# A change to a kernel

A Trainium2 kernel in Tile for eight cores. Each change is traced through the code before it is run; then its result is given, and at the end why.

## The inputs

From the reference program:

~~~python
kernel_name = 'mk_adaln_d2_jaxref_r8_7e34f6'
~~~

The reference program's inputs, by name, type and shape, before any split over the cores:

~~~text
L0_attn_x: bfloat16 [8, 256, 128]
L0_attn_W_qkv: bfloat16 [128, 384]
L0_attn_b_qkv: bfloat16 [384]
L0_attn_W_out: bfloat16 [128, 128]
L0_attn_b_out: bfloat16 [128]
L0_ffn_Wfc_s: bfloat16 [128, 512]
L0_ffn_bfc_s: bfloat16 [512]
L0_ffn_Wproj_s: bfloat16 [512, 128]
L0_ffn_bproj_s: bfloat16 [128]
L0_ffn_Wr: bfloat16 [128, 8]
L0_ffn_Wfc: bfloat16 [8, 128, 512]
L0_ffn_bfc: bfloat16 [8, 512]
L0_ffn_Wproj: bfloat16 [8, 512, 128]
L0_ffn_bproj: bfloat16 [8, 128]
L0_c: bfloat16 [8, 128]
L0_wmod: bfloat16 [128, 768]
L1_attn_w_q: bfloat16 [16, 64, 128]
L1_attn_w_k: bfloat16 [16, 64, 128]
L1_attn_w_v: bfloat16 [16, 64, 128]
L1_attn_w_o: bfloat16 [128, 1024]
L1_ffn_gate_w: bfloat16 [128, 16]
L1_ffn_gate_b: bfloat16 [16]
L1_ffn_shared_wg: bfloat16 [128, 64]
L1_ffn_shared_wu: bfloat16 [128, 64]
L1_ffn_shared_wd: bfloat16 [64, 128]
L1_ffn_experts_wg: bfloat16 [16, 128, 64]
L1_ffn_experts_wu: bfloat16 [16, 128, 64]
L1_ffn_experts_wd: bfloat16 [16, 64, 128]
L1_c: bfloat16 [8, 128]
L1_wmod: bfloat16 [128, 768]
~~~

## The kernel

This version passes the check below.

~~~python
from concourse import mybir
import concourse.bass as bass
from concourse.masks import make_causal_mask
P = 128
BF = mybir.dt.bfloat16
F32 = mybir.dt.float32
AF = mybir.ActivationFunctionType
OP = mybir.AluOpType
X = mybir.AxisListType.X
EPS = 1e-5
NEG = -1e30
def input_shard_spec():
    b = ("core_a", "core_b", "hbm")
    return {"L0_attn_x": (b, None, None), "L0_c": (b, None), "L1_c": (b, None)}
def bc(ap, axis, n):
    shape = list(ap.shape)
    return ap.unsqueeze(axis).broadcast_to(shape[:axis] + [n] + shape[axis:])
class Net:
    def __init__(self, tc, ins, outs):
        self.tc, self.nc, self.ins, self.outs = tc, tc.nc, ins, outs
    def sb(self, name, shape, dt=BF):
        return self.wp.tile(shape, dt, name=name)
    def load_weights(self):
        nc, i, sb = self.nc, self.ins, self.sb
        q0, q1, q2 = nc.sync, nc.scalar, nc.gpsimd
        self.x_in = sb("x_in", [P, 2, P])
        q0.dma_start(out=self.x_in[:], in_=i["L0_attn_x"][0].rearrange("(t p) d -> p t d", p=P))
        self.c = sb("c", [P, 2])
        q1.dma_start(out=self.c[:, 0:1], in_=i["L0_c"][:].rearrange("o d -> d o"), allow_slow_non_contiguous=True)
        self.wmod = [sb("wmod0", [P, 768]), sb("wmod1", [P, 768])]
        q0.dma_start(out=self.wmod[0][:], in_=i["L0_wmod"][:, :])
        self.Wqkv = sb("Wqkv", [P, 384])
        q1.dma_start(out=self.Wqkv[:], in_=i["L0_attn_W_qkv"][:, :])
        self.bqk = sb("bqk", [P, 2])
        q0.dma_start(out=self.bqk[:], in_=i["L0_attn_b_qkv"][0:256].rearrange("(c p) -> p c", p=P), allow_slow_non_contiguous=True)
        self.bv = sb("bv", [1, P])
        q1.dma_start(out=self.bv[:], in_=i["L0_attn_b_qkv"][256:384].unsqueeze(0))
        q1.dma_start(out=self.c[:, 1:2], in_=i["L1_c"][:].rearrange("o d -> d o"), allow_slow_non_contiguous=True)
        self.Wout = sb("Wout", [P, P])
        q1.dma_start(out=self.Wout[:], in_=i["L0_attn_W_out"][:, :])
        self.bout = sb("bout", [1, P])
        q1.dma_start(out=self.bout[:], in_=i["L0_attn_b_out"][:].unsqueeze(0))
        self.Wr = sb("Wr", [P, 8])
        q0.dma_start(out=self.Wr[:], in_=i["L0_ffn_Wr"][:, :])
        self.Wfc = sb("Wfc", [P, 9, 512])
        self.Wpr = sb("Wpr", [P, 9, 4, P])
        self.bfc = sb("bfc", [4, 9, P])
        self.bpr = sb("bpr", [9, P])
        q0.dma_start(out=self.bfc[:, 0:8, :], in_=i["L0_ffn_bfc"][:].rearrange("e (c p) -> c e p", p=P))
        q0.dma_start(out=self.bfc[:, 8, :], in_=i["L0_ffn_bfc_s"][:].rearrange("(c p) -> c p", p=P))
        q0.dma_start(out=self.bpr[0:8, :], in_=i["L0_ffn_bproj"][:, :])
        q0.dma_start(out=self.bpr[8:9, :], in_=i["L0_ffn_bproj_s"][:].unsqueeze(0))
        q0.dma_start(out=self.Wfc[:, 8, :], in_=i["L0_ffn_Wfc_s"][:, :])
        q0.dma_start(out=self.Wpr[:, 8, :, :], in_=i["L0_ffn_Wproj_s"][:].rearrange("(c p) d -> p c d", p=P))
        for e in range(0, 8, 4):
            q0.dma_start(out=self.Wfc[:, e:e + 4, :], in_=i["L0_ffn_Wfc"][e:e + 4].rearrange("e p f -> p e f"))
            q0.dma_start(out=self.Wpr[:, e:e + 4, :, :], in_=i["L0_ffn_Wproj"][e:e + 4].rearrange("e (c p) d -> p e c d", p=P))
        self.wq = sb("wq", [P, 8, P])
        self.wk = sb("wk", [P, 8, P])
        self.wv = sb("wv", [P, 8, P])
        self.wo = sb("wo", [P, 1024])
        for t, nm in ((self.wq, "w_q"), (self.wk, "w_k"), (self.wv, "w_v")):
            q2.dma_start(out=t[:], in_=i["L1_attn_" + nm].rearrange("h q d -> (h q) d").rearrange("(c p) d -> p c d", p=P))
        q2.dma_start(out=self.wo[:], in_=i["L1_attn_w_o"][:, :])
        q0.dma_start(out=self.wmod[1][:], in_=i["L1_wmod"][:, :])
        self.gw = sb("gw", [P, 16])
        self.gbias = sb("gbias", [1, 16])
        q0.dma_start(out=self.gw[:], in_=i["L1_ffn_gate_w"][:, :])
        q0.dma_start(out=self.gbias[:], in_=i["L1_ffn_gate_b"][:].unsqueeze(0))
        self.wg = sb("wg", [P, 17, 64])
        self.wu = sb("wu", [P, 17, 64])
        self.wd = sb("wd", [P, 9, P])
        q0.dma_start(out=self.wg[:, 0:16, :], in_=i["L1_ffn_experts_wg"][:].rearrange("e d f -> d e f"))
        q0.dma_start(out=self.wu[:, 0:16, :], in_=i["L1_ffn_experts_wu"][:].rearrange("e d f -> d e f"))
        q0.dma_start(out=self.wd[:, 0:8, :], in_=i["L1_ffn_experts_wd"][:].rearrange("e f d -> (e f) d").rearrange("(c p) d -> p c d", p=P))
        q0.dma_start(out=self.wg[:, 16, :], in_=i["L1_ffn_shared_wg"][:, :])
        q0.dma_start(out=self.wu[:, 16, :], in_=i["L1_ffn_shared_wu"][:, :])
        q0.dma_start(out=self.wd[0:64, 8, :], in_=i["L1_ffn_shared_wd"][:, :])
    def consts(self):
        nc, sb = self.nc, self.sb
        self.I = sb("ident", [P, P])
        nc.gpsimd.memset(self.I[:], 1.0)
        nc.gpsimd.affine_select(out=self.I[:], in_=self.I[:], compare_op=OP.is_equal, fill=0.0, base=0, pattern=[[-1, P]], channel_multiplier=1)
        self.mask = sb("cmask", [P, P])
        make_causal_mask(nc, self.mask[:], NEG)
        self.hmask = sb("hmask", [P, 16, P])
        nc.gpsimd.memset(self.hmask[:], 1.0)
        nc.gpsimd.affine_select(out=self.hmask[:], in_=self.hmask[:], compare_op=OP.is_ge, fill=0.0, base=0, pattern=[[-8, 16], [0, P]], channel_multiplier=1)
        nc.gpsimd.affine_select(out=self.hmask[:], in_=self.hmask[:], compare_op=OP.is_ge, fill=0.0, base=7, pattern=[[8, 16], [0, P]], channel_multiplier=-1)
        self.E4 = sb("E4", [4, 4, P])
        nc.gpsimd.memset(self.E4[:], 1.0)
        nc.gpsimd.affine_select(out=self.E4[:], in_=self.E4[:], compare_op=OP.is_equal, fill=0.0, base=0, pattern=[[-1, 4], [0, P]], channel_multiplier=1)
        self.mhalf = sb("mhalf", [P, 1], F32)
        nc.gpsimd.memset(self.mhalf[:], -0.5)
        self.ones = sb("ones_row", [1, P])
        nc.gpsimd.memset(self.ones[:], 1.0)
        self.R = sb("recips", [P, 4, 16], F32)
        self.Va0 = [sb("Va0_%d" % t, [P, 16, 9]) for t in range(2)]
        self.Va1 = [sb("Va1_%d" % t, [P, 16, 65]) for t in range(2)]
        for t in range(2):
            nc.gpsimd.memset(self.Va0[t][:, :, 8:9], 1.0)
            nc.gpsimd.memset(self.Va1[t][:, :, 64:65], 1.0)
    def modulation(self, l):
        nc = self.nc
        c, w = self.c[:, l:l + 1], self.wmod[l]
        th = self.sb("mod_th%d" % l, [P, 1], F32)
        nc.scalar.activation(th[:], c, AF.Tanh, scale=0.5)
        s2 = self.sb("mod_s%d" % l, [P, 1], F32)
        nc.vector.scalar_tensor_tensor(s2[:], th[:], 1.0, c, OP.add, OP.mult)
        sc = self.sb("mod_sc%d" % l, [P, 1])
        nc.vector.tensor_scalar(sc[:], s2[:], 0.5, None, OP.mult)
        scb = self.sb("mod_scb%d" % l, [P, P])
        nc.vector.tensor_copy(scb[:], sc[:].broadcast_to([P, P]))
        pc = self.ps_sm()
        for k, j in enumerate((0, 1, 3, 4)):
            nc.tensor.matmul(pc[:, k:k + 1], lhsT=w[:, j * P:(j + 1) * P], rhs=sc[:], start=True, stop=True)
        col = self.sb("mod_col%d" % l, [P, 4], F32)
        nc.vector.tensor_copy(col[:, 0:4:2], pc[:, 0:4:2])
        nc.vector.tensor_scalar(col[:, 1:4:2], pc[:, 1:4:2], 1.0, None, OP.add)
        pr = self.ps_sm()
        nc.tensor.matmul(pr[:, 0:P], lhsT=scb[:], rhs=w[:, 2 * P:3 * P], start=True, stop=True)
        nc.tensor.matmul(pr[:, P:2 * P], lhsT=scb[:], rhs=w[:, 5 * P:6 * P], start=True, stop=True)
        mag = self.sb("mod_mag%d" % l, [P, 256], F32)
        neg = self.sb("mod_neg%d" % l, [P, 256], F32)
        nc.vector.tensor_scalar(neg[:], pr[:, 0:256], -1.0, 0.25, OP.mult, OP.max)
        nc.vector.scalar_tensor_tensor(mag[:], pr[:, 0:256], 0.25, neg[:], OP.max, OP.max)
        sg = self.sb("mod_sg%d" % l, [P, 256], F32)
        nc.vector.tensor_scalar(sg[:], pr[:, 0:256], 0.0, 2.0, OP.is_ge, OP.mult)
        g = self.sb("mod_g%d" % l, [P, 256], F32)
        nc.vector.scalar_tensor_tensor(g[:], sg[:], -1.0, mag[:], OP.add, OP.mult)
        return col, g
    def ps_sm(self, dt=F32, shape=None):
        return self.psm.tile(shape or [P, 512], dt, name="ps_sm", tag="sm")
    def ps_big(self, shape=None, dt=F32):
        return self.pbig.tile(shape or [P, 1024], dt, name="ps_big", tag="big")
    def wk_(self, name, shape, dt=BF):
        return self.work.tile(shape, dt, name=name)
    def prep_l1(self):
        nc = self.nc
        self.A = self.sb("A", [P, 16, P])
        for c in range(2):
            big = self.ps_big([P, 2, 4, P])
            for k in range(4):
                pair = 4 * c + k
                for par in range(2):
                    s = slice(64 * par, 64 * par + 64)
                    nc.tensor.matmul(big[:, par, k, :], lhsT=self.wq[s, pair, :], rhs=self.wk[s, pair, :], start=True, stop=True)
            dst = self.A[:].rearrange("p (c k r) d -> p c r k d", c=2, r=2)[:, c]
            for par in range(2):
                nc.vector.tensor_copy(dst[:, par], big[:, par])
        self.WvT = self.sb("WvT", [P, 8, P])
        pv = self.ps_sm(BF, [P, 8, P])
        for k in range(8):
            nc.tensor.transpose(pv[:, k, :], self.wv[:, k, :], self.I[:])
        nc.vector.tensor_copy(self.WvT[:], pv[:])
    def prep_wo(self):
        nc = self.nc
        self.WoT = self.sb("WoT", [P, 8, P])
        po = self.ps_sm(BF, [P, 8, P])
        for k in range(8):
            nc.tensor.transpose(po[:, k, :], self.wo[:, k * P:(k + 1) * P], self.I[:])
        ga = self.g1[:, 0:P]
        nc.vector.tensor_tensor(self.WoT[:], po[:], bc(ga, 1, 8), OP.mult)
    def ln(self, x, col, k):
        nc = self.nc
        st = self.wk_("ln_st", [P, 6], F32)
        nc.vector.bn_stats(st[:], x)
        mv = self.wk_("ln_mv", [P, 2], F32)
        nc.vector.bn_aggr(mv[:], st[:])
        rs = self.wk_("ln_rs", [P, 1], F32)
        ve = self.wk_("ln_ve", [P, 1], F32)
        nc.vector.tensor_scalar(ve[:], mv[:, 1:2], EPS, None, OP.add)
        nc.gpsimd.tensor_tensor(rs[:], ve[:], self.mhalf[:], OP.pow)
        xn = self.wk_("ln_xn", [P, P])
        nc.vector.tensor_scalar(xn[:], x, mv[:, 0:1], rs[:], OP.subtract, OP.mult)
        pt = self.ps_sm(BF, [P, P])
        nc.tensor.transpose(pt[:], xn[:], self.I[:])
        hT = self.wk_("hT", [P, P])
        nc.vector.tensor_scalar(hT[:], pt[:], col[:, 2 * k + 1:2 * k + 2], col[:, 2 * k:2 * k + 1], OP.mult, OP.add)
        return hT
    def scores(self, lk, Qm, t, kts, scale):
        nc = self.nc
        out = {}
        for kt in kts:
            PT = self.wk_("PT%d" % kt, [P, 16, P])
            for c in range(2):
                big = self.ps_big([P, 2, 4, P])
                for b in range(2):
                    h0 = 8 * c + 4 * b
                    nc.tensor.matmul(big[:, b], lhsT=lk[kt], rhs=Qm[:, h0:h0 + 4, :], start=True, stop=kt != t)
                    if kt == t:
                        nc.tensor.matmul(big[:, b], lhsT=self.mask[:], rhs=bc(self.I[:], 1, 4), start=False, stop=True)
                nc.scalar.activation(PT[:, 8 * c:8 * c + 8, :], big[:].rearrange("p a b q -> p (a b) q"), AF.Exp, scale=scale)
            out[kt] = PT
        return out
    def attn0(self, t, x):
        nc = self.nc
        hT = self.ln(x, self.col0, 0)
        pq = self.ps_sm(F32, [P, 3, P])
        nc.tensor.matmul(pq[:, 0], lhsT=self.Wqkv[:, 0:P], rhs=hT[:], start=True, stop=True)
        nc.tensor.matmul(pq[:, 1], lhsT=self.Wqkv[:, P:2 * P], rhs=hT[:], start=True, stop=True)
        nc.tensor.matmul(pq[:, 2], lhsT=hT[:], rhs=self.Wqkv[:, 2 * P:3 * P], start=True, stop=False)
        nc.tensor.matmul(pq[:, 2], lhsT=self.ones[:], rhs=self.bv[:], start=False, stop=True)
        qT = self.wk_("qT", [P, P])
        nc.scalar.activation(qT[:], pq[:, 0], AF.Identity, bias=self.bqk[:, 0:1])
        kT = self.wk_("kT", [P, P])
        nc.scalar.activation(kT[:], pq[:, 1], AF.Identity, bias=self.bqk[:, 1:2])
        nc.vector.tensor_copy(self.Va0[t][:, :, 0:8], pq[:, 2].rearrange("p (h e) -> p h e", h=16))
        self.kT0[t] = kT
        Qm = self.wk_("Qm", [P, 16, P])
        nc.vector.tensor_tensor(Qm[:], self.hmask[:], bc(qT[:], 1, 16), OP.mult)
        PT = self.scores([k[:] for k in self.kT0[:t + 1]], Qm, t, range(t + 1), 8.0 ** -0.5)
        po = self.ps_sm(F32, [P, 16, 9])
        for h in range(16):
            for kt in range(t + 1):
                nc.tensor.matmul(po[:, h, :], lhsT=PT[kt][:, h, :], rhs=self.Va0[kt][:, h, :], start=kt == 0, stop=kt == t)
        r = self.R[:, t, :]
        nc.vector.reciprocal(r, po[:, :, 8])
        On = self.wk_("On0", [P, 16, 8])
        nc.vector.tensor_tensor(On[:], po[:, :, 0:8], bc(r, 2, 8), OP.mult)
        pt = self.ps_sm(BF, [P, P])
        nc.tensor.transpose(pt[:], On[:].rearrange("p h e -> p (h e)"), self.I[:])
        OT = self.wk_("OT0", [P, P])
        nc.vector.tensor_copy(OT[:], pt[:])
        py = self.ps_sm(F32, [P, P])
        nc.tensor.matmul(py[:], lhsT=self.ones[:], rhs=self.boutg[:], start=True, stop=False)
        nc.tensor.matmul(py[:], lhsT=OT[:], rhs=self.Woutg[:], start=False, stop=True)
        x1 = self.wk_("x1", [P, P], F32)
        nc.vector.tensor_tensor(x1[:], py[:], x, OP.add)
        return x1
    def moe0(self, t, x1):
        nc = self.nc
        hT = self.ln(x1[:], self.col0, 1)
        pl = self.ps_sm(F32, [P, 8])
        nc.tensor.matmul(pl[:], lhsT=hT[:], rhs=self.Wr[:], start=True, stop=True)
        lg = self.wk_("lg0", [P, 8], F32)
        nc.vector.tensor_copy(lg[:], pl[:])
        m8 = self.wk_("m8", [P, 8], F32)
        nc.vector.max(m8[:], lg[:])
        d = self.wk_("gd", [P, 1], F32)
        nc.vector.tensor_tensor(d[:], m8[:, 0:1], m8[:, 1:2], OP.subtract)
        th = self.wk_("gth", [P, 1], F32)
        nc.scalar.activation(th[:], d[:], AF.Tanh, scale=0.5)
        ch = self.wk_("gch", [P, 1], F32)
        nc.vector.tensor_scalar(ch[:], th[:], -0.5, 0.5, OP.mult, OP.add)
        u = self.wk_("gu", [P, 8], F32)
        nc.vector.tensor_scalar(u[:], lg[:], m8[:, 1:2], ch[:], OP.is_ge, OP.mult)
        v = self.wk_("gv", [P, 8], F32)
        nc.vector.tensor_scalar(v[:], lg[:], m8[:, 0:1], th[:], OP.is_ge, OP.mult)
        gate = self.wk_("gate", [P, 8], F32)
        nc.vector.tensor_tensor(gate[:], u[:], v[:], OP.add)
        gb9 = self.wk_("gate9", [P, 9])
        nc.vector.tensor_copy(gb9[:, 0:8], gate[:])
        nc.gpsimd.memset(gb9[:, 8:9], 1.0)
        pg = self.ps_sm(BF, [9, P])
        nc.tensor.transpose(pg[:], gb9[:], self.I[:])
        gT = self.wk_("gT", [9, P])
        nc.vector.tensor_copy(gT[:], pg[:])
        acc = None
        for grp in ((8, 0), (1, 2), (3, 4), (5, 6), (7,)):
            n = len(grp)
            big = self.ps_big([P, 2, 4, P])
            for b, e in enumerate(grp):
                nc.tensor.matmul(big[:, b], lhsT=self.bfc[:, e, :], rhs=self.E4[:], start=True, stop=False)
                for c in range(4):
                    nc.tensor.matmul(big[:, b, c, :], lhsT=self.Wfc[:, e, c * P:(c + 1) * P], rhs=hT[:], start=False, stop=c == 3)
            G = self.wk_("G", [P, 2, 4, P])
            nc.scalar.activation(G[:, 0:n], big[:, 0:n], AF.Gelu_apprx_tanh)
            py = self.ps_sm(F32, [P, 2, P])
            for b, e in enumerate(grp):
                if e == 8:
                    nc.tensor.matmul(py[:, b], lhsT=gT[:], rhs=self.bpr[:], start=True, stop=False)
                for c in range(4):
                    nc.tensor.matmul(py[:, b], lhsT=G[:, b, c, :], rhs=self.Wpr[:, e, c, :], start=c == 0 and e != 8, stop=c == 3)
            for b, e in enumerate(grp):
                a2 = self.wk_("acc", [P, P], F32)
                if e == 8:
                    nc.vector.tensor_copy(a2[:], py[:, b])
                else:
                    nc.vector.scalar_tensor_tensor(a2[:], py[:, b], gate[:, e:e + 1], acc[:], OP.mult, OP.add)
                acc = a2
        z = self.wk_("z", [P, P], F32)
        nc.vector.tensor_tensor(z[:], acc[:], self.g0[:, P:2 * P], OP.mult)
        x2 = self.wk_("x2", [P, P], F32)
        nc.vector.tensor_tensor(x2[:], z[:], x1[:], OP.add)
        return x2
    def attn1(self, t, x2):
        nc = self.nc
        hT = self.ln(x2[:], self.col1, 0)
        h3 = self.wk_("h3_%d" % t, [P, P])
        nc.vector.tensor_copy(h3[:], hT[:])
        self.h3[t] = h3
        QA = self.wk_("QA", [P, 16, P])
        for c in range(2):
            big = self.ps_big([P, 8, P])
            for k in range(8):
                nc.tensor.matmul(big[:, k, :], lhsT=self.A[:, 8 * c + k, :], rhs=h3[:], start=True, stop=True)
            if c == 0:
                nc.scalar.copy(QA[:, 0:8, :], big[:])
            else:
                nc.vector.tensor_copy(QA[:, 8:16, :], big[:])
        big = self.ps_big([P, 16, 64])
        WvT = self.WvT[:].rearrange("p c d -> p (c d)")
        bigf = big[:].rearrange("p h e -> p (h e)")
        for b in range(2):
            nc.tensor.matmul(bigf[:, 512 * b:512 * b + 512], lhsT=h3[:], rhs=WvT[:, 512 * b:512 * b + 512], start=True, stop=True)
        nc.vector.tensor_copy(self.Va1[t][:, :, 0:64], big[:])
        PT = self.scores([k[:] for k in self.h3[:t + 1]], QA, t, range(t + 1), 0.125)
        On = self.wk_("On1", [P, 16, 64])
        for h0, h1 in ((0, 6), (6, 12), (12, 16)):
            po = self.ps_sm(F32, [P, 6, 65])
            for h in range(h0, h1):
                for kt in range(t + 1):
                    nc.tensor.matmul(po[:, h - h0, :], lhsT=PT[kt][:, h, :], rhs=self.Va1[kt][:, h, :], start=kt == 0, stop=kt == t)
            r = self.R[:, 2 + t, h0:h1]
            nc.vector.reciprocal(r, po[:, 0:h1 - h0, 64])
            nc.vector.tensor_tensor(On[:, h0:h1], po[:, 0:h1 - h0, 0:64], bc(r, 2, 64), OP.mult)
        pt = self.ps_sm(BF, [P, 8, P])
        Onf = On[:].rearrange("p h e -> p (h e)")
        for k in range(8):
            nc.tensor.transpose(pt[:, k, :], Onf[:, k * P:(k + 1) * P], self.I[:])
        OT = self.wk_("OT1", [P, 8, P])
        nc.vector.tensor_copy(OT[:], pt[:])
        py = self.ps_sm(F32, [P, P])
        for k in range(8):
            nc.tensor.matmul(py[:], lhsT=OT[:, k, :], rhs=self.WoT[:, k, :], start=k == 0, stop=k == 7)
        x3 = self.wk_("x3", [P, P], F32)
        nc.vector.tensor_tensor(x3[:], py[:], x2[:], OP.add)
        return x3
    def ffn1(self, t, x3):
        nc = self.nc
        hT = self.ln(x3[:], self.col1, 1)
        pl = self.ps_sm(F32, [P, 16])
        nc.tensor.matmul(pl[:], lhsT=hT[:], rhs=self.gw[:], start=True, stop=False)
        nc.tensor.matmul(pl[:], lhsT=self.ones[:], rhs=self.gbias[:], start=False, stop=True)
        lg = self.wk_("lg1", [P, 16], F32)
        nc.vector.tensor_copy(lg[:], pl[:])
        m8 = self.wk_("m8", [P, 8], F32)
        nc.vector.max(m8[:], lg[:])
        ex = self.wk_("sgx", [P, 16], F32)
        nc.scalar.activation(ex[:], lg[:], AF.Exp, scale=-1.0)
        e1 = self.wk_("sge", [P, 16], F32)
        nc.vector.tensor_scalar(e1[:], ex[:], 1.0, None, OP.add)
        sg = self.wk_("sgs", [P, 16], F32)
        nc.vector.reciprocal(sg[:], e1[:])
        gm = self.wk_("gm", [P, 16], F32)
        gs = self.wk_("gs", [P, 1], F32)
        nc.vector.scalar_tensor_tensor(gm[:], lg[:], m8[:, 1:2], sg[:], OP.is_ge, OP.mult, accum_out=gs[:])
        gr = self.wk_("gr", [P, 1], F32)
        nc.vector.reciprocal(gr[:], gs[:])
        gate = self.wk_("gate16", [P, 16, 64])
        nc.vector.tensor_scalar(gate[:], bc(gm[:], 2, 64), gr[:], 0.5, OP.mult, OP.mult)
        gatef = gate[:].rearrange("p e f -> p (e f)")
        bg = self.ps_big([P, 8, P])
        bu = self.ps_big([P, 8, P])
        wgf = self.wg[:].rearrange("p e f -> p (e f)")
        wuf = self.wu[:].rearrange("p e f -> p (e f)")
        psh = self.ps_sm(F32, [64, 2, P])
        for k in range(8):
            nc.tensor.matmul(bg[:, k, :], lhsT=wgf[:, k * P:(k + 1) * P], rhs=hT[:], start=True, stop=True)
        nc.tensor.matmul(psh[:, 0], lhsT=self.wg[:, 16, :], rhs=hT[:], start=True, stop=True)
        for k in range(8):
            nc.tensor.matmul(bu[:, k, :], lhsT=wuf[:, k * P:(k + 1) * P], rhs=hT[:], start=True, stop=True)
        nc.tensor.matmul(psh[:, 1], lhsT=self.wu[:, 16, :], rhs=hT[:], start=True, stop=True)
        th = self.wk_("th", [P, 8, P], F32)
        nc.scalar.activation(th[:], bg[:], AF.Tanh, scale=0.5)
        ths = self.wk_("ths", [64, P], F32)
        nc.scalar.activation(ths[:], psh[:, 0], AF.Tanh, scale=0.5)
        a1 = self.wk_("a1", [P, 8, P], F32)
        nc.vector.scalar_tensor_tensor(a1[:], th[:], 1.0, bg[:], OP.add, OP.mult)
        a2 = self.wk_("a2", [P, 8, P])
        nc.vector.tensor_tensor(a2[:], a1[:], bu[:], OP.mult)
        s1 = self.wk_("s1", [64, P], F32)
        nc.vector.scalar_tensor_tensor(s1[:], ths[:], 1.0, psh[:, 0], OP.add, OP.mult)
        s2 = self.wk_("s2", [64, P])
        nc.vector.scalar_tensor_tensor(s2[:], s1[:], 0.5, psh[:, 1], OP.mult, OP.mult)
        pG = self.ps_big([P, 8, P])
        for k in range(8):
            nc.tensor.matmul(pG[:, k, :], lhsT=gatef[:, k * P:(k + 1) * P], rhs=self.I[:], start=True, stop=True)
        a3 = self.wk_("a3", [P, 8, P])
        nc.vector.tensor_tensor(a3[:], a2[:], pG[:], OP.mult)
        py = self.ps_sm(F32, [P, P])
        nc.tensor.matmul(py[:], lhsT=hT[:], rhs=self.I[:], start=True, stop=False)
        nc.tensor.matmul(py[:], lhsT=s2[:], rhs=self.wd[0:64, 8, :], start=False, stop=False)
        for k in range(8):
            nc.tensor.matmul(py[:], lhsT=a3[:, k, :], rhs=self.wd[:, k, :], start=False, stop=k == 7)
        z = self.wk_("z", [P, P], F32)
        nc.vector.tensor_tensor(z[:], py[:], self.g1[:, P:2 * P], OP.mult)
        nc.vector.tensor_tensor(self.mine[:, t, :], z[:], x3[:], OP.add)
    def run(self):
        tc, nc = self.tc, self.nc
        with (
            tc.tile_pool(name="wts", bufs=1) as self.wp,
            tc.tile_pool(name="work", bufs=2) as self.work,
            tc.tile_pool(name="pbig", bufs=2, space=bass.MemoryType.PSUM) as self.pbig,
            tc.tile_pool(name="psm", bufs=4, space=bass.MemoryType.PSUM) as self.psm,
        ):
            self.load_weights()
            self.consts()
            self.mine = self.sb("mine", [P, 2, P])
            self.kT0, self.h3 = [None, None], [None, None]
            self.col0, self.g0 = self.modulation(0)
            self.Woutg = self.sb("Woutg", [P, P])
            nc.vector.tensor_tensor(self.Woutg[:], self.Wout[:], self.g0[:, 0:P], OP.mult)
            self.boutg = self.sb("boutg", [1, P])
            nc.vector.tensor_tensor(self.boutg[:], self.bout[:], self.g0[0:1, 0:P], OP.mult)
            x1 = [self.attn0(t, self.x_in[:, t, :]) for t in range(2)]
            self.prep_l1()
            x2 = [self.moe0(t, x1[t]) for t in range(2)]
            self.col1, self.g1 = self.modulation(1)
            self.prep_wo()
            x3 = [self.attn1(t, x2[t]) for t in range(2)]
            for t in range(2):
                self.ffn1(t, x3[t])
            every = self.sb("every", [P, 8, 256])
            mine = self.mine[:].rearrange("p t d -> p (t d)")
            with tc.collective(replica_groups=[list(range(8))], shared_outs=[every[:]], sems=1) as cc:
                (recv,) = cc.sems
                cc.remote_dma_broadcast_einops(every[:], mine, remote_sem=recv, repeat="R p f -> S p R f")
                cc.wait_inc(recv, 16, acquire=[every[:]])
            out = self.outs[0].rearrange("r (t p) d -> p r t d", p=P)
            ev = every[:].rearrange("p r (t d) -> p r t d", t=2)
            for t in range(2):
                (nc.sync, nc.scalar)[t].dma_start(out=out[:, :, t], in_=ev[:, :, t])
def kernel(tc, ins, outs):
    Net(tc, ins, outs).run()
~~~

## The check

Each version is built for the chip and then run in the instruction-level simulator with its race detector on. The run must end, and the outputs must be finite and agree with the reference within bounds. A version can fail by a data race, a semaphore race, a deadlock, NaN or inf, wrong values, a read of memory that it has not written, or a refusal by the build. The simulator fills memory that was never written with NaN and refuses most reads of bytes that still belong to an earlier tile. Tile gives a tile its slot at its first write; tiles of one tag take their slots in the order in which the code first writes them, while other ready work may be reordered; a deadlock over slots is found when the kernel is built. The race detector takes semaphore waits and drains, with what follows from them, as order. Queue order serves between TensorE's matmuls and transposes, except in the row-tile case below; on another engine it does not order a compute instruction's write after an earlier compute instruction's read, whatever the distance. It also counts as data races, when nothing orders them, two engines on one PSUM bank and 32-partition quadrant, reads included; two matmuls from different row tiles of one tiling mode into one bank and quadrant; and two Pool instructions in which different Q7 cores both read or both write the same 16 partitions, the cores being counted from each operand's start partition. A wait on an engine's compute instruction covers its earlier compute instructions. Most reads of SBUF or PSUM bytes last written under another tensor's name are refused, padding included.

## Change 1, to the kernel above

~~~diff
--- before.py
+++ after.py
@@ -22,84 +22,93 @@
         return self.wp.tile(shape, dt, name=name)
     def load_weights(self):
         nc, i, sb = self.nc, self.ins, self.sb
-        q0, q1, q2 = nc.sync, nc.scalar, nc.gpsimd
+        q = nc.sync
+        def ld(t, src):
+            q.dma_start(out=t, in_=src, allow_slow_non_contiguous=True)
         self.x_in = sb("x_in", [P, 2, P])
-        q0.dma_start(out=self.x_in[:], in_=i["L0_attn_x"][0].rearrange("(t p) d -> p t d", p=P))
+        ld(self.x_in[:], i["L0_attn_x"][0].rearrange("(t p) d -> p t d", p=P))
         self.c = sb("c", [P, 2])
-        q1.dma_start(out=self.c[:, 0:1], in_=i["L0_c"][:].rearrange("o d -> d o"), allow_slow_non_contiguous=True)
+        ld(self.c[:, 0:1], i["L0_c"][:].rearrange("o d -> d o"))
         self.wmod = [sb("wmod0", [P, 768]), sb("wmod1", [P, 768])]
-        q0.dma_start(out=self.wmod[0][:], in_=i["L0_wmod"][:, :])
+        ld(self.wmod[0][:], i["L0_wmod"][:, :])
         self.Wqkv = sb("Wqkv", [P, 384])
-        q1.dma_start(out=self.Wqkv[:], in_=i["L0_attn_W_qkv"][:, :])
+        ld(self.Wqkv[:], i["L0_attn_W_qkv"][:, :])
         self.bqk = sb("bqk", [P, 2])
-        q0.dma_start(out=self.bqk[:], in_=i["L0_attn_b_qkv"][0:256].rearrange("(c p) -> p c", p=P), allow_slow_non_contiguous=True)
-        self.bv = sb("bv", [1, P])
-        q1.dma_start(out=self.bv[:], in_=i["L0_attn_b_qkv"][256:384].unsqueeze(0))
-        q1.dma_start(out=self.c[:, 1:2], in_=i["L1_c"][:].rearrange("o d -> d o"), allow_slow_non_contiguous=True)
+        ld(self.bqk[:], i["L0_attn_b_qkv"][0:256].rearrange("(c p) -> p c", p=P))
+        self.rows = sb("rows", [P, 272])
+        nc.vector.memset(self.rows[:], 0.0)
+        ld(self.rows[0:1, 0:P], i["L0_attn_b_qkv"][256:384].unsqueeze(0))
         self.Wout = sb("Wout", [P, P])
-        q1.dma_start(out=self.Wout[:], in_=i["L0_attn_W_out"][:, :])
+        ld(self.Wout[:], i["L0_attn_W_out"][:, :])
         self.bout = sb("bout", [1, P])
-        q1.dma_start(out=self.bout[:], in_=i["L0_attn_b_out"][:].unsqueeze(0))
+        ld(self.bout[:], i["L0_attn_b_out"][:].unsqueeze(0))
         self.Wr = sb("Wr", [P, 8])
-        q0.dma_start(out=self.Wr[:], in_=i["L0_ffn_Wr"][:, :])
+        ld(self.Wr[:], i["L0_ffn_Wr"][:, :])
         self.Wfc = sb("Wfc", [P, 9, 512])
-        self.Wpr = sb("Wpr", [P, 9, 4, P])
-        self.bfc = sb("bfc", [4, 9, P])
-        self.bpr = sb("bpr", [9, P])
-        q0.dma_start(out=self.bfc[:, 0:8, :], in_=i["L0_ffn_bfc"][:].rearrange("e (c p) -> c e p", p=P))
-        q0.dma_start(out=self.bfc[:, 8, :], in_=i["L0_ffn_bfc_s"][:].rearrange("(c p) -> c p", p=P))
-        q0.dma_start(out=self.bpr[0:8, :], in_=i["L0_ffn_bproj"][:, :])
-        q0.dma_start(out=self.bpr[8:9, :], in_=i["L0_ffn_bproj_s"][:].unsqueeze(0))
-        q0.dma_start(out=self.Wfc[:, 8, :], in_=i["L0_ffn_Wfc_s"][:, :])
-        q0.dma_start(out=self.Wpr[:, 8, :, :], in_=i["L0_ffn_Wproj_s"][:].rearrange("(c p) d -> p c d", p=P))
-        for e in range(0, 8, 4):
-            q0.dma_start(out=self.Wfc[:, e:e + 4, :], in_=i["L0_ffn_Wfc"][e:e + 4].rearrange("e p f -> p e f"))
-            q0.dma_start(out=self.Wpr[:, e:e + 4, :, :], in_=i["L0_ffn_Wproj"][e:e + 4].rearrange("e (c p) d -> p e c d", p=P))
+        self.Wpr = sb("Wpr", [P, 36, P])
+        self.bfc = sb("bfc", [P, 36])
+        self.bpr = sb("bpr", [P, P])
+        nc.vector.memset(self.bpr[:], 0.0)
+        ld(self.Wfc[:, 8, :], i["L0_ffn_Wfc_s"][:, :])
+        ld(self.bfc[:, 32:36], i["L0_ffn_bfc_s"][:].rearrange("(p c) -> p c", c=4))
+        ld(self.bfc[:, 0:32], i["L0_ffn_bfc"][:].rearrange("e f -> (e f)").rearrange("(p c) -> p c", c=32))
+        ld(self.Wfc[:, 0:8, :], i["L0_ffn_Wfc"][:].rearrange("e p f -> p e f"))
+        ld(self.Wpr[:, 32:36, :], i["L0_ffn_Wproj_s"][:].rearrange("(p c) d -> p c d", c=4))
+        ld(self.Wpr[:, 0:32, :], i["L0_ffn_Wproj"][:].rearrange("e f d -> (e f) d").rearrange("(p c) d -> p c d", c=32))
+        ld(self.bpr[0:8, :], i["L0_ffn_bproj"][:, :])
+        ld(self.bpr[8:9, :], i["L0_ffn_bproj_s"][:].unsqueeze(0))
         self.wq = sb("wq", [P, 8, P])
         self.wk = sb("wk", [P, 8, P])
         self.wv = sb("wv", [P, 8, P])
         self.wo = sb("wo", [P, 1024])
-        for t, nm in ((self.wq, "w_q"), (self.wk, "w_k"), (self.wv, "w_v")):
-            q2.dma_start(out=t[:], in_=i["L1_attn_" + nm].rearrange("h q d -> (h q) d").rearrange("(c p) d -> p c d", p=P))
-        q2.dma_start(out=self.wo[:], in_=i["L1_attn_w_o"][:, :])
-        q0.dma_start(out=self.wmod[1][:], in_=i["L1_wmod"][:, :])
+        for t, nm in ((self.wq, "w_q"), (self.wk, "w_k")):
+            ld(t[:], i["L1_attn_" + nm][:].rearrange("h q d -> (h q) d").rearrange("(c p) d -> p c d", p=P))
+        ld(self.wv[:], i["L1_attn_w_v"][:].rearrange("h q d -> (h q) d").rearrange("(p c) d -> p c d", c=8))
+        ld(self.c[:, 1:2], i["L1_c"][:].rearrange("o d -> d o"))
+        ld(self.wmod[1][:], i["L1_wmod"][:, :])
+        ld(self.wo[:], i["L1_attn_w_o"][:, :])
         self.gw = sb("gw", [P, 16])
-        self.gbias = sb("gbias", [1, 16])
-        q0.dma_start(out=self.gw[:], in_=i["L1_ffn_gate_w"][:, :])
-        q0.dma_start(out=self.gbias[:], in_=i["L1_ffn_gate_b"][:].unsqueeze(0))
-        self.wg = sb("wg", [P, 17, 64])
-        self.wu = sb("wu", [P, 17, 64])
+        ld(self.gw[:], i["L1_ffn_gate_w"][:, :])
+        ld(self.rows[0:1, 256:272], i["L1_ffn_gate_b"][:].unsqueeze(0))
+        self.wg = sb("wg", [P, 18, 64])
+        self.wu = sb("wu", [P, 18, 64])
         self.wd = sb("wd", [P, 9, P])
-        q0.dma_start(out=self.wg[:, 0:16, :], in_=i["L1_ffn_experts_wg"][:].rearrange("e d f -> d e f"))
-        q0.dma_start(out=self.wu[:, 0:16, :], in_=i["L1_ffn_experts_wu"][:].rearrange("e d f -> d e f"))
-        q0.dma_start(out=self.wd[:, 0:8, :], in_=i["L1_ffn_experts_wd"][:].rearrange("e f d -> (e f) d").rearrange("(c p) d -> p c d", p=P))
-        q0.dma_start(out=self.wg[:, 16, :], in_=i["L1_ffn_shared_wg"][:, :])
-        q0.dma_start(out=self.wu[:, 16, :], in_=i["L1_ffn_shared_wu"][:, :])
-        q0.dma_start(out=self.wd[0:64, 8, :], in_=i["L1_ffn_shared_wd"][:, :])
+        for t in (self.wg, self.wu):
+            nc.vector.memset(t[:, 17, :], 0.0)
+        nc.vector.memset(self.wd[64:128, 8, :], 0.0)
+        ld(self.wg[:, 0:16, :], i["L1_ffn_experts_wg"][:].rearrange("e d f -> d e f"))
+        ld(self.wg[:, 16, :], i["L1_ffn_shared_wg"][:, :])
+        ld(self.wu[:, 0:16, :], i["L1_ffn_experts_wu"][:].rearrange("e d f -> d e f"))
+        ld(self.wu[:, 16, :], i["L1_ffn_shared_wu"][:, :])
+        ld(self.wd[:, 0:8, :], i["L1_ffn_experts_wd"][:].rearrange("e f d -> (e f) d").rearrange("(p c) d -> p c d", c=8))
+        ld(self.wd[0:64, 8, :], i["L1_ffn_shared_wd"][:, :])
     def consts(self):
         nc, sb = self.nc, self.sb
+        self.mhalf = sb("mhalf", [P, 1], F32)
+        nc.gpsimd.memset(self.mhalf[:], -0.5)
         self.I = sb("ident", [P, P])
         nc.gpsimd.memset(self.I[:], 1.0)
         nc.gpsimd.affine_select(out=self.I[:], in_=self.I[:], compare_op=OP.is_equal, fill=0.0, base=0, pattern=[[-1, P]], channel_multiplier=1)
+        hm = sb("hm", [P, 16])
+        nc.gpsimd.memset(hm[:], 1.0)
+        nc.gpsimd.affine_select(out=hm[:], in_=hm[:], compare_op=OP.is_ge, fill=0.0, base=0, pattern=[[-8, 16]], channel_multiplier=1)
+        nc.gpsimd.affine_select(out=hm[:], in_=hm[:], compare_op=OP.is_ge, fill=0.0, base=7, pattern=[[8, 16]], channel_multiplier=-1)
         self.mask = sb("cmask", [P, P])
         make_causal_mask(nc, self.mask[:], NEG)
         self.hmask = sb("hmask", [P, 16, P])
-        nc.gpsimd.memset(self.hmask[:], 1.0)
-        nc.gpsimd.affine_select(out=self.hmask[:], in_=self.hmask[:], compare_op=OP.is_ge, fill=0.0, base=0, pattern=[[-8, 16], [0, P]], channel_multiplier=1)
-        nc.gpsimd.affine_select(out=self.hmask[:], in_=self.hmask[:], compare_op=OP.is_ge, fill=0.0, base=7, pattern=[[8, 16], [0, P]], channel_multiplier=-1)
-        self.E4 = sb("E4", [4, 4, P])
-        nc.gpsimd.memset(self.E4[:], 1.0)
-        nc.gpsimd.affine_select(out=self.E4[:], in_=self.E4[:], compare_op=OP.is_equal, fill=0.0, base=0, pattern=[[-1, 4], [0, P]], channel_multiplier=1)
-        self.mhalf = sb("mhalf", [P, 1], F32)
-        nc.gpsimd.memset(self.mhalf[:], -0.5)
-        self.ones = sb("ones_row", [1, P])
-        nc.gpsimd.memset(self.ones[:], 1.0)
+        nc.vector.tensor_copy(self.hmask[:, 0:8], bc(hm[:, 0:8], 2, P))
+        nc.scalar.copy(self.hmask[:, 8:16], bc(hm[:, 8:16], 2, P))
+        self.e0 = sb("e0", [P, P])
+        nc.vector.tensor_copy(self.e0[:], self.I[:, 0:1].broadcast_to([P, P]))
         self.R = sb("recips", [P, 4, 16], F32)
         self.Va0 = [sb("Va0_%d" % t, [P, 16, 9]) for t in range(2)]
         self.Va1 = [sb("Va1_%d" % t, [P, 16, 65]) for t in range(2)]
+        self.gpad = [sb("gpad%d" % t, [P, P]) for t in range(2)]
         for t in range(2):
             nc.gpsimd.memset(self.Va0[t][:, :, 8:9], 1.0)
             nc.gpsimd.memset(self.Va1[t][:, :, 64:65], 1.0)
+            nc.gpsimd.memset(self.gpad[t][:], 0.0)
+            nc.gpsimd.memset(self.gpad[t][:, 8:9], 1.0)
     def modulation(self, l):
         nc = self.nc
         c, w = self.c[:, l:l + 1], self.wmod[l]
@@ -147,12 +156,12 @@
                     nc.tensor.matmul(big[:, par, k, :], lhsT=self.wq[s, pair, :], rhs=self.wk[s, pair, :], start=True, stop=True)
             dst = self.A[:].rearrange("p (c k r) d -> p c r k d", c=2, r=2)[:, c]
             for par in range(2):
-                nc.vector.tensor_copy(dst[:, par], big[:, par])
+                (nc.vector.tensor_copy, nc.scalar.copy)[par](dst[:, par], big[:, par])
         self.WvT = self.sb("WvT", [P, 8, P])
         pv = self.ps_sm(BF, [P, 8, P])
         for k in range(8):
             nc.tensor.transpose(pv[:, k, :], self.wv[:, k, :], self.I[:])
-        nc.vector.tensor_copy(self.WvT[:], pv[:])
+        nc.vector.tensor_copy(self.WvT[:].rearrange("d a b -> d (a b)").rearrange("d (p c) -> d c p", c=8), pv[:])
     def prep_wo(self):
         nc = self.nc
         self.WoT = self.sb("WoT", [P, 8, P])
@@ -168,9 +177,7 @@
         mv = self.wk_("ln_mv", [P, 2], F32)
         nc.vector.bn_aggr(mv[:], st[:])
         rs = self.wk_("ln_rs", [P, 1], F32)
-        ve = self.wk_("ln_ve", [P, 1], F32)
-        nc.vector.tensor_scalar(ve[:], mv[:, 1:2], EPS, None, OP.add)
-        nc.gpsimd.tensor_tensor(rs[:], ve[:], self.mhalf[:], OP.pow)
+        nc.gpsimd.scalar_tensor_tensor(rs[:], mv[:, 1:2], EPS, self.mhalf[:], OP.add, OP.pow)
         xn = self.wk_("ln_xn", [P, P])
         nc.vector.tensor_scalar(xn[:], x, mv[:, 0:1], rs[:], OP.subtract, OP.mult)
         pt = self.ps_sm(BF, [P, P])
@@ -200,7 +207,7 @@
         nc.tensor.matmul(pq[:, 0], lhsT=self.Wqkv[:, 0:P], rhs=hT[:], start=True, stop=True)
         nc.tensor.matmul(pq[:, 1], lhsT=self.Wqkv[:, P:2 * P], rhs=hT[:], start=True, stop=True)
         nc.tensor.matmul(pq[:, 2], lhsT=hT[:], rhs=self.Wqkv[:, 2 * P:3 * P], start=True, stop=False)
-        nc.tensor.matmul(pq[:, 2], lhsT=self.ones[:], rhs=self.bv[:], start=False, stop=True)
+        nc.tensor.matmul(pq[:, 2], lhsT=self.e0[:], rhs=self.rows[:, 0:P], start=False, stop=True)
         qT = self.wk_("qT", [P, P])
         nc.scalar.activation(qT[:], pq[:, 0], AF.Identity, bias=self.bqk[:, 0:1])
         kT = self.wk_("kT", [P, P])
@@ -223,7 +230,7 @@
         OT = self.wk_("OT0", [P, P])
         nc.vector.tensor_copy(OT[:], pt[:])
         py = self.ps_sm(F32, [P, P])
-        nc.tensor.matmul(py[:], lhsT=self.ones[:], rhs=self.boutg[:], start=True, stop=False)
+        nc.tensor.matmul(py[:], lhsT=self.e0[:], rhs=self.rows[:, P:2 * P], start=True, stop=False)
         nc.tensor.matmul(py[:], lhsT=OT[:], rhs=self.Woutg[:], start=False, stop=True)
         x1 = self.wk_("x1", [P, P], F32)
         nc.vector.tensor_tensor(x1[:], py[:], x, OP.add)
@@ -249,36 +256,43 @@
         nc.vector.tensor_scalar(v[:], lg[:], m8[:, 0:1], th[:], OP.is_ge, OP.mult)
         gate = self.wk_("gate", [P, 8], F32)
         nc.vector.tensor_tensor(gate[:], u[:], v[:], OP.add)
-        gb9 = self.wk_("gate9", [P, 9])
+        gb9 = self.gpad[t]
         nc.vector.tensor_copy(gb9[:, 0:8], gate[:])
-        nc.gpsimd.memset(gb9[:, 8:9], 1.0)
-        pg = self.ps_sm(BF, [9, P])
+        ge = self.wk_("ge", [P, 8, 16])
+        nc.vector.tensor_copy(ge[:], bc(gate[:], 2, 16))
+        pg = self.ps_sm(BF, [P, P])
         nc.tensor.transpose(pg[:], gb9[:], self.I[:])
-        gT = self.wk_("gT", [9, P])
+        gT = self.wk_("gT", [P, P])
         nc.vector.tensor_copy(gT[:], pg[:])
-        acc = None
-        for grp in ((8, 0), (1, 2), (3, 4), (5, 6), (7,)):
-            n = len(grp)
-            big = self.ps_big([P, 2, 4, P])
-            for b, e in enumerate(grp):
-                nc.tensor.matmul(big[:, b], lhsT=self.bfc[:, e, :], rhs=self.E4[:], start=True, stop=False)
-                for c in range(4):
-                    nc.tensor.matmul(big[:, b, c, :], lhsT=self.Wfc[:, e, c * P:(c + 1) * P], rhs=hT[:], start=False, stop=c == 3)
-            G = self.wk_("G", [P, 2, 4, P])
+        pG = self.ps_sm(F32, [P, P])
+        nc.tensor.matmul(pG[:], lhsT=ge[:].rearrange("p e r -> p (e r)"), rhs=self.I[:], start=True, stop=True)
+        GB = self.wk_("GB", [P, P])
+        nc.vector.tensor_copy(GB[:], pG[:])
+        fce = self.Wfc[:, 0:8, :].rearrange("d e f -> d (e f)").rearrange("d (p c) -> d c p", c=32)
+        fcs = self.Wfc[:, 8, :].rearrange("d (p c) -> d c p", c=4)
+        py = self.psm1.tile([P, P], F32, name="py", tag="py")
+        groups = [(32, 36), (0, 8), (8, 16), (16, 24), (24, 32)]
+        first = True
+        for c0, c1 in groups:
+            n = c1 - c0
+            big = self.ps_big([P, 8, P])
+            for k in range(0, n, 4):
+                nc.tensor.matmul(big[:, k:k + 4, :], lhsT=self.I[:], rhs=bc(self.bfc[:, c0 + k:c0 + k + 4], 2, P), start=True, stop=False)
+                for j in range(k, k + 4):
+                    c = c0 + j
+                    w = fcs[:, c - 32, :] if c >= 32 else fce[:, c, :]
+                    nc.tensor.matmul(big[:, j, :], lhsT=w, rhs=hT[:], start=False, stop=j == k + 3)
+            G = self.wk_("G", [P, 8, P])
             nc.scalar.activation(G[:, 0:n], big[:, 0:n], AF.Gelu_apprx_tanh)
-            py = self.ps_sm(F32, [P, 2, P])
-            for b, e in enumerate(grp):
-                if e == 8:
-                    nc.tensor.matmul(py[:, b], lhsT=gT[:], rhs=self.bpr[:], start=True, stop=False)
-                for c in range(4):
-                    nc.tensor.matmul(py[:, b], lhsT=G[:, b, c, :], rhs=self.Wpr[:, e, c, :], start=c == 0 and e != 8, stop=c == 3)
-            for b, e in enumerate(grp):
-                a2 = self.wk_("acc", [P, P], F32)
-                if e == 8:
-                    nc.vector.tensor_copy(a2[:], py[:, b])
-                else:
-                    nc.vector.scalar_tensor_tensor(a2[:], py[:, b], gate[:, e:e + 1], acc[:], OP.mult, OP.add)
-                acc = a2
+            if c0 < 32:
+                Gg = self.wk_("Gg", [P, 8, P])
+                nc.vector.tensor_tensor(Gg[:], G[:], bc(GB[:], 1, 8), OP.mult)
+            else:
+                Gg = G
+                nc.tensor.matmul(py[:], lhsT=gT[:], rhs=self.bpr[:], start=True, stop=False)
+            for j in range(n):
+                nc.tensor.matmul(py[:], lhsT=Gg[:, j, :], rhs=self.Wpr[:, c0 + j, :], start=False, stop=c0 + j == 31)
+        acc = py
         z = self.wk_("z", [P, P], F32)
         nc.vector.tensor_tensor(z[:], acc[:], self.g0[:, P:2 * P], OP.mult)
         x2 = self.wk_("x2", [P, P], F32)
@@ -304,7 +318,7 @@
         bigf = big[:].rearrange("p h e -> p (h e)")
         for b in range(2):
             nc.tensor.matmul(bigf[:, 512 * b:512 * b + 512], lhsT=h3[:], rhs=WvT[:, 512 * b:512 * b + 512], start=True, stop=True)
-        nc.vector.tensor_copy(self.Va1[t][:, :, 0:64], big[:])
+        nc.scalar.copy(self.Va1[t][:, :, 0:64], big[:])
         PT = self.scores([k[:] for k in self.h3[:t + 1]], QA, t, range(t + 1), 0.125)
         On = self.wk_("On1", [P, 16, 64])
         for h0, h1 in ((0, 6), (6, 12), (12, 16)):
@@ -332,7 +346,7 @@
         hT = self.ln(x3[:], self.col1, 1)
         pl = self.ps_sm(F32, [P, 16])
         nc.tensor.matmul(pl[:], lhsT=hT[:], rhs=self.gw[:], start=True, stop=False)
-        nc.tensor.matmul(pl[:], lhsT=self.ones[:], rhs=self.gbias[:], start=False, stop=True)
+        nc.tensor.matmul(pl[:], lhsT=self.e0[:], rhs=self.rows[:, 256:272], start=False, stop=True)
         lg = self.wk_("lg1", [P, 16], F32)
         nc.vector.tensor_copy(lg[:], pl[:])
         m8 = self.wk_("m8", [P, 8], F32)
@@ -348,40 +362,42 @@
         nc.vector.scalar_tensor_tensor(gm[:], lg[:], m8[:, 1:2], sg[:], OP.is_ge, OP.mult, accum_out=gs[:])
         gr = self.wk_("gr", [P, 1], F32)
         nc.vector.reciprocal(gr[:], gs[:])
-        gate = self.wk_("gate16", [P, 16, 64])
-        nc.vector.tensor_scalar(gate[:], bc(gm[:], 2, 64), gr[:], 0.5, OP.mult, OP.mult)
-        gatef = gate[:].rearrange("p e f -> p (e f)")
+        ge = self.wk_("ge1", [P, 16, 8])
+        nc.vector.tensor_scalar(ge[:], bc(gm[:], 2, 8), gr[:], 0.5, OP.mult, OP.mult)
+        pG = self.ps_sm(F32, [P, P])
+        nc.tensor.matmul(pG[:], lhsT=ge[:].rearrange("p e r -> p (e r)"), rhs=self.I[:], start=True, stop=True)
+        GB = self.wk_("GB1", [P, P])
+        nc.scalar.copy(GB[:], pG[:])
         bg = self.ps_big([P, 8, P])
         bu = self.ps_big([P, 8, P])
-        wgf = self.wg[:].rearrange("p e f -> p (e f)")
-        wuf = self.wu[:].rearrange("p e f -> p (e f)")
-        psh = self.ps_sm(F32, [64, 2, P])
-        for k in range(8):
-            nc.tensor.matmul(bg[:, k, :], lhsT=wgf[:, k * P:(k + 1) * P], rhs=hT[:], start=True, stop=True)
-        nc.tensor.matmul(psh[:, 0], lhsT=self.wg[:, 16, :], rhs=hT[:], start=True, stop=True)
-        for k in range(8):
-            nc.tensor.matmul(bu[:, k, :], lhsT=wuf[:, k * P:(k + 1) * P], rhs=hT[:], start=True, stop=True)
-        nc.tensor.matmul(psh[:, 1], lhsT=self.wu[:, 16, :], rhs=hT[:], start=True, stop=True)
+        wgf = self.wg[:, 0:16].rearrange("d e f -> d (e f)").rearrange("d (p c) -> d c p", c=8)
+        wuf = self.wu[:, 0:16].rearrange("d e f -> d (e f)").rearrange("d (p c) -> d c p", c=8)
+        wgs = self.wg[:, 16:18].rearrange("d e f -> d (e f)")
+        wus = self.wu[:, 16:18].rearrange("d e f -> d (e f)")
+        psh = self.ps_sm(F32, [P, 2, P])
+        for k in range(8):
+            nc.tensor.matmul(bg[:, k, :], lhsT=wgf[:, k, :], rhs=hT[:], start=True, stop=True)
+        nc.tensor.matmul(psh[:, 0], lhsT=wgs, rhs=hT[:], start=True, stop=True)
+        for k in range(8):
+            nc.tensor.matmul(bu[:, k, :], lhsT=wuf[:, k, :], rhs=hT[:], start=True, stop=True)
+        nc.tensor.matmul(psh[:, 1], lhsT=wus, rhs=hT[:], start=True, stop=True)
         th = self.wk_("th", [P, 8, P], F32)
         nc.scalar.activation(th[:], bg[:], AF.Tanh, scale=0.5)
-        ths = self.wk_("ths", [64, P], F32)
+        ths = self.wk_("ths", [P, P], F32)
         nc.scalar.activation(ths[:], psh[:, 0], AF.Tanh, scale=0.5)
         a1 = self.wk_("a1", [P, 8, P], F32)
         nc.vector.scalar_tensor_tensor(a1[:], th[:], 1.0, bg[:], OP.add, OP.mult)
         a2 = self.wk_("a2", [P, 8, P])
         nc.vector.tensor_tensor(a2[:], a1[:], bu[:], OP.mult)
-        s1 = self.wk_("s1", [64, P], F32)
+        s1 = self.wk_("s1", [P, P], F32)
         nc.vector.scalar_tensor_tensor(s1[:], ths[:], 1.0, psh[:, 0], OP.add, OP.mult)
-        s2 = self.wk_("s2", [64, P])
+        s2 = self.wk_("s2", [P, P])
         nc.vector.scalar_tensor_tensor(s2[:], s1[:], 0.5, psh[:, 1], OP.mult, OP.mult)
-        pG = self.ps_big([P, 8, P])
-        for k in range(8):
-            nc.tensor.matmul(pG[:, k, :], lhsT=gatef[:, k * P:(k + 1) * P], rhs=self.I[:], start=True, stop=True)
         a3 = self.wk_("a3", [P, 8, P])
-        nc.vector.tensor_tensor(a3[:], a2[:], pG[:], OP.mult)
+        nc.vector.tensor_tensor(a3[:], a2[:], bc(GB[:], 1, 8), OP.mult)
         py = self.ps_sm(F32, [P, P])
         nc.tensor.matmul(py[:], lhsT=hT[:], rhs=self.I[:], start=True, stop=False)
-        nc.tensor.matmul(py[:], lhsT=s2[:], rhs=self.wd[0:64, 8, :], start=False, stop=False)
+        nc.tensor.matmul(py[:], lhsT=s2[:], rhs=self.wd[:, 8, :], start=False, stop=False)
         for k in range(8):
             nc.tensor.matmul(py[:], lhsT=a3[:, k, :], rhs=self.wd[:, k, :], start=False, stop=k == 7)
         z = self.wk_("z", [P, P], F32)
@@ -393,7 +409,8 @@
             tc.tile_pool(name="wts", bufs=1) as self.wp,
             tc.tile_pool(name="work", bufs=2) as self.work,
             tc.tile_pool(name="pbig", bufs=2, space=bass.MemoryType.PSUM) as self.pbig,
-            tc.tile_pool(name="psm", bufs=4, space=bass.MemoryType.PSUM) as self.psm,
+            tc.tile_pool(name="psm", bufs=3, space=bass.MemoryType.PSUM) as self.psm,
+            tc.tile_pool(name="psm1", bufs=1, space=bass.MemoryType.PSUM) as self.psm1,
         ):
             self.load_weights()
             self.consts()
@@ -402,8 +419,7 @@
             self.col0, self.g0 = self.modulation(0)
             self.Woutg = self.sb("Woutg", [P, P])
             nc.vector.tensor_tensor(self.Woutg[:], self.Wout[:], self.g0[:, 0:P], OP.mult)
-            self.boutg = self.sb("boutg", [1, P])
-            nc.vector.tensor_tensor(self.boutg[:], self.bout[:], self.g0[0:1, 0:P], OP.mult)
+            nc.vector.tensor_tensor(self.rows[0:1, P:2 * P], self.bout[:], self.g0[0:1, 0:P], OP.mult)
             x1 = [self.attn0(t, self.x_in[:, t, :]) for t in range(2)]
             self.prep_l1()
             x2 = [self.moe0(t, x1[t]) for t in range(2)]
~~~

### Trace

1. Hunks in order.
- `load_weights`: every load goes to one queue. New tiles are `rows [P,272]`, `Wpr [P,36,P]`, `bfc [P,36]`, `bpr [P,P]`, and `wg`/`wu [P,18,64]`. `Wpr`, `wv` and `wd` are read as `(p c)`. There are zero memsets on VectorE.
- `consts`: adds `hm`, `e0` and `gpad`; `E4` and `ones` go.
- `prep_l1`: the A copies are split over two engines, and `WvT` is written permuted.
- `ln`: one Pool instruction replaces a VectorE and a Pool instruction.
- `attn0`: bias matmuls use `e0` and `rows`.
- `moe0`: 36 hidden chunks, gates applied to G, one PSUM accumulator `py`.
- `attn1`: Va1 copy moves to ScalarE.
- `ffn1`: permuted chunks, gate transposed once, shared expert padded to 128.
- `run`: `psm` bufs 3, `psm1` bufs 1, `boutg` becomes `rows[0:1, P:2P]`.

2. Do removed names survive? `self.ones` was used in the `bv`, `boutg` and `gbias` matmuls, and all three now read `self.e0`. `E4` was used once, in the replaced `moe0` loop. `self.bout` is still loaded and read in `run`. No dangling name remains.

3. `rows`: is any byte unwritten at a matmul? `nc.vector.memset(self.rows[:], 0.0)` covers 128 x 272, then row 0 gets 0:128 and 256:272 by DMA and 128:256 from `run`, before the `attn0` call. With `e0[p,m] = I[p,0]`, only p=0 is 1, so the product is row 0 broadcast to 128 rows. Rows 1 to 127 are zero rather than NaN, so 0 x 0 stays 0. The memset is what makes the 128-row contraction sound. Tile orders the memset before the DMAs.

4. `bpr` and `gpad`: `bpr` is zeroed, then rows 0:8 and 8:9 are loaded. `gpad[t]` is zeroed, column 8 set to 1.0, columns 0:8 overwritten with the gates. Its transpose `pg [P,P]` gives gT rows 0..7 as gates, row 8 as ones, the rest zero. gT.T @ bpr is therefore the gated projection bias plus the shared one. The two Pool memsets both start at partition 0, so each Q7 core writes its own 16 partitions both times: no overlap of different cores.

5. Do the `moe0` indices agree? `Wpr[p,c]` for c < 32 holds flat row 32p+c of (e f). First, c=0, p=0: row 0. Middle, c=15, p=64: row 2063, expert 4, f=15. Last, c=31, p=127: row 4095. `fce[:, c, p]` is column 32p+c of `Wfc[:, 0:8]` flattened, and `bfc[p,c]` is flat 32p+c: the same order. Expert = 32p // 512 = p // 16, and `ge [P,8,16]` flattened puts expert e in columns 16e..16e+15. `ge.T @ I` gives GB[p,q] = gate of token q for expert p//16. It agrees. The shared expert uses 4p+c in `fcs`, `bfc[:, 32:36]` and `Wpr[:, 32:36]`, consistent too.

6. Could the flags lose a partial sum? The bias matmul with `start=True` covers `big[:, k:k+4, :]`, 4 x 128 x 4 = 2048 bytes, one bank. Per the Trainium skill's PSUM page, first_mm clears that bank's bits and overwrites; the four following matmuls have `start=False` and add. For k=4 the bank is the second, so k=0's sums stay. `out[p,j,q] = bfc[p,c0+k+j]` through the identity.
`py` stays open across five groups. Its start is in group (32,36), the first; its stop comes at c0+j=31, the last. It sits alone in a `psm1` bank, so no other start clears it. For the shared group `Gg = G` reads j 0..3, exactly `G[:, 0:4]`.

7. PSUM space: big is 4096 bytes, two banks, x 2 = 4; `psm` 3; `psm1` 1. Total 8 of 8 banks.

8. Does bufs=3 or the single `py` slot close a cycle? Walking in code order: in `moe0`, pl, pg and pG each end with a copy before the next is needed. In `ffn1`, pl and pG end at copies, psh lives until `s2`, then py comes. At most two small tiles are needed at once. bg and bu fill both big slots until `a2`; no third big tile is needed before that, since the big pG is gone. py for t=1 waits on `z` of t=0, whose inputs all precede it. The sequential order can always advance and tags follow it, so no cycle is found.

9. Work pool with two slots: kT, x1, x2 and x3 hold two live tiles each; G and Gg alternate, the reader of each old one being earlier code. In the shared group G is read directly by matmuls, before the third G. Clean.

10. `prep_l1`: ScalarE now reads `big[:,1]` while VectorE reads `big[:,0]`. Each par is 4 x 128 x 4 = 2048 bytes, so they are different banks. The row tiles (partitions 0:64 and 64:128) also write different banks. The skill's collision rule concerns one bank and quadrant, so neither pair meets.
WvT: pv[d,k,p] = wv row 8p+k, and the destination `d (p c) -> d c p` writes flat column 8p+k. The natural order is restored for `attn1`.

11. `ffn1`: `wd[p,c]` is row 8p+c, expert p // 8 (64/8); `ge1 [P,16,8]` repeats 8 times. `wgf[:,k,p]` is column 8p+k. It matches. The factor 0.5 is kept in `ge`, as in the old gate. `wgs` is 128 columns, 64 shared and 64 from slot 17, zeroed by memset. psh rows 64..127 are 0, tanh(0)=0, s2 is 0, and `wd[64:128, 8, :]` is zeroed. Finite and correct. `psh[:,0]` is read by ScalarE while PE may write `psh[:,1]` in the same bank; Tile serialises one tensor's bank between engines.

12. `hm`: 1 where 0 <= p-8h <= 7. The copies broadcast along the last axis to [P,8,P] each, heads 0:8 and 8:16, disjoint bytes. Equivalent to the old mask.

13. Is `nc.gpsimd.scalar_tensor_tensor(rs, mv[:,1:2], EPS, mhalf, add, pow)` legal? The operands are all SBUF, so the PSUM bar on GpSimd is not touched; it computes (var+EPS)^-0.5, as before. Whether the builder admits this form on Pool the Trainium skill does not say. Nothing printed refuses it; this stays open.

14. Precision: gates and gated G are rounded to bf16, while sums remain fp32 in PSUM, as the matmul operands already were. The loss is a bf16 rounding, unlikely to break bounds. The routing comparisons still use fp32 `lg`.

15. Weighing: layouts, padding, flags, banks and slots all agree. The riskiest new access is the 128-row contraction over `rows`, `bpr` and the shared padding, closed by the zero memsets such as `nc.vector.memset(self.bpr[:], 0.0)`. The residual doubt is the Pool instruction of step 13, then rounding. The forecast is a pass.

Verdict before the run: it passes the check (chance of passing: 84 in 100).

### Result

The version was refused by the build.

~~~text
ValueError: I-237: Engine Pool is invalid for TensorScalarPtr instruction. Must be DVE. A scalar_tensor_tensor runs only on the Vector engine (DVE), and the compiler refuses the program. Use nc.vector.scalar_tensor_tensor
~~~

## Trying a fix

Step 13 left this open: whether the builder admits `scalar_tensor_tensor` on Pool. Error I-237 answers it: Engine Pool is invalid for a TensorScalarPtr instruction, which must be on DVE. The only such call on `nc.gpsimd` is the one in `ln`. A repair needs the earlier pair: the add on VectorE, the pow on Pool.

~~~diff
--- before.py
+++ after.py
@@ -178,5 +178,7 @@
         nc.vector.bn_aggr(mv[:], st[:])
         rs = self.wk_("ln_rs", [P, 1], F32)
-        nc.gpsimd.scalar_tensor_tensor(rs[:], mv[:, 1:2], EPS, self.mhalf[:], OP.add, OP.pow)
+        ve = self.wk_("ln_ve", [P, 1], F32)
+        nc.vector.tensor_scalar(ve[:], mv[:, 1:2], EPS, None, OP.add)
+        nc.gpsimd.tensor_tensor(rs[:], ve[:], self.mhalf[:], OP.pow)
         xn = self.wk_("ln_xn", [P, P])
         nc.vector.tensor_scalar(xn[:], x, mv[:, 0:1], rs[:], OP.subtract, OP.mult)
~~~

The three lines stand in the version that passes, so the builder accepts both instructions and the refused form is gone. They add one small tile `ln_ve`, 4 bytes of data per partition, with two slots. The risk is a fault that the refusal hid: the permuted weight views, the broadcast moving operand over `bfc`, or the bf16 rounding of the gates. The indices and the eight PSUM banks agree on paper, so a pass is likely. Chance of passing: 80 in 100.

The patched version passed the check.

The run confirms that the build accepts the restored pair and that the rest of change 1 passes with it; the patched version was not run on a chip. The patch cures the fault. It gives up only the fusion in `ln`, and no other `scalar_tensor_tensor` stands on Pool. "A repair needs the earlier pair" is too strong: the run shows only that the earlier pair is one repair.

## Why change 1 failed

The deciding rule comes from the build's message: a `scalar_tensor_tensor` runs only on the Vector engine. Operands in SBUF and an unchanged formula do not lift it. Before the change `ln` kept clear of the rule, because `nc.vector.tensor_scalar` added `EPS` and Pool ran only a `tensor_tensor` with `OP.pow`.

On a chip. The build refuses this version, so no program exists and nothing reaches a chip.

The trace in hindsight. Step 13 met the right line and asked the right question, then let the forecast go past it. "Nothing printed refuses it; this stays open" was weighed as a small doubt beside a pass at 84.

The printed code held a warning: every other `scalar_tensor_tensor` stands on `nc.vector`, and the passing `ln` gave Pool only the `tensor_tensor` with `OP.pow`. The fused Pool form was a pairing of instruction and engine without a precedent in the kernel. The new `nc.vector.memset` was another, and the patched version keeps it and passes, so a missing precedent is a hint and not a proof.

Step 8 says that bg and bu "fill both big slots until `a2`"; bg is last read by `a1`, and only bu is held until `a2`. The conclusion is unaffected.

The layout, padding and bank reasoning of steps 5, 6, 10 and 11 is consistent with the pass of the patched version, which keeps those lines.

To carry over. When a change writes a `scalar_tensor_tensor`, whether by fusing two instructions or by moving one to another engine, check that the engine named on the line is `nc.vector`; on `nc.gpsimd` the build refuses it, even with SBUF operands and an ALU operation such as `OP.pow` that Pool accepts in `tensor_tensor`.
